# Stage one, first octet: new order of the ScalarE and VectorE set-up work (gate tanh, ones copy, split of the key weights) around the first token tiles

A Trainium2 kernel in raw Bass, reviewed for correctness before it was run.

## The reference

~~~python
import numpy as np
import jax
import jax.numpy as jnp
def _softmax(x, axis=-1):
    return jax.nn.softmax(x, axis=axis)
def _gelu(x):
    return jax.nn.gelu(x, approximate=True)
def _silu(x):
    return jax.nn.silu(x)
def _sigmoid(x):
    return jax.nn.sigmoid(x)
def _layernorm(x, axis=-1, eps=1e-05):
    m = jnp.mean(x, axis=axis, keepdims=True)
    v = jnp.var(x, axis=axis, keepdims=True)
    return (x - m) / jnp.sqrt(v + eps)
def _scatter_add(tgt, idx, src, axis=0):
    return tgt.at[idx].add(src)
def _segment_sum(src, seg, n):
    return jax.ops.segment_sum(src, seg, n)
kernel_name = 'mk_flamingo_gated_d1_seqx_r8_0db9f5'
def setup_inputs(seed: int=0):
    np.random.seed(seed)
    _w = jnp.asarray
    def _rec_inputs():
        import jax
        import jax.numpy as jnp
        _rk = jax.random.key(seed)
        x = -0.0005207 + 1.001 * jax.random.normal(jax.random.fold_in(_rk, 1), (32, 64, 512), jnp.float32)
        _lenS = 64 - jax.random.randint(jax.random.fold_in(_rk, 7), (32,), 0, max(1, 64 // 4) + 1, jnp.int32)
        _lenS2 = 64 - jax.random.randint(jax.random.fold_in(_rk, 8), (32,), 0, max(1, 64 // 4) + 1, jnp.int32)
        _ctx_4096P = jax.random.normal(jax.random.fold_in(_rk, 11), (32, 16, 512), jnp.float32)
        _ctx_4096c = jax.random.dirichlet(jax.random.fold_in(_rk, 511), 0.3 * jnp.ones((16,), jnp.float32), (32, 64))
        _ctx_4096t = jnp.einsum('bsk,bkd->bsd', _ctx_4096c, _ctx_4096P)
        _ctx_4096t = _ctx_4096t * jax.lax.rsqrt(jnp.mean(jnp.square(_ctx_4096t)) + 1e-12) * 0.953939
        ctx_4096 = -0.00010331 + 0.999899 * (_ctx_4096t + 0.3 * jax.random.normal(jax.random.fold_in(_rk, 611), (32, 64, 512), jnp.float32))
        _g = jax.random.normal(jax.random.fold_in(_rk, 9001), (2, 1), jnp.float32)
        _g = jnp.sign(_g) * jnp.maximum(jnp.abs(_g), 1.0) + (_g == 0) * 1.0
        g_xattn = _g[0]
        g_ffn = _g[1]
        return (x, ctx_4096, g_xattn, g_ffn)
    x, ctx_4096, g_xattn, g_ffn = _rec_inputs()
    def _L0_xattn_setup():
        import jax, jax.numpy as jnp
        import numpy as np
        import math
        HIDDEN = 512
        N_HEADS = 32
        HEAD_DIM = 128
        N_KV_HEADS = 4
        N_GROUPS = N_HEADS // N_KV_HEADS
        key = jax.random.key(seed)
        ks = jax.random.split(key, 6)
        B, NL, S = (8, 64, 512)
        latents = jax.random.normal(ks[0], (B, NL, HIDDEN), dtype=jnp.float32)
        context = jax.random.normal(ks[1], (B, S, HIDDEN), dtype=jnp.float32)
        scale = 1.0 / math.sqrt(HIDDEN)
        Wq = jax.random.normal(ks[2], (HIDDEN, N_HEADS * HEAD_DIM), dtype=jnp.float32) * scale
        Wk = jax.random.normal(ks[3], (HIDDEN, N_KV_HEADS * HEAD_DIM), dtype=jnp.float32) * scale
        Wv = jax.random.normal(ks[4], (HIDDEN, N_KV_HEADS * HEAD_DIM), dtype=jnp.float32) * scale
        Wo = jax.random.normal(ks[5], (N_HEADS * HEAD_DIM, HIDDEN), dtype=jnp.float32) * scale
        return {'latents': latents, 'context': context, 'Wq': Wq, 'Wk': Wk, 'Wv': Wv, 'Wo': Wo}
    _L0_xattn_all = _L0_xattn_setup()
    _L0_xattn_in = {k: v for k, v in _L0_xattn_all.items() if k in ('Wq', 'Wk', 'Wv', 'Wo')}
    del _L0_xattn_all
    def _L0_ffn_setup():
        import jax, jax.numpy as jnp
        import numpy as np
        DIM = 512
        INTER = 128
        E = 16
        GROUPS = 4
        LIM = 2
        K = 2
        SHARED_INTER = 2 * INTER
        SCALE = 1.0
        key = jax.random.key(seed)
        ks = jax.random.split(key, 16)
        def n(k, shape, s=0.02):
            return jax.random.normal(k, shape, jnp.float32) * s
        return {'x': jax.random.normal(ks[0], (1, 256, DIM), jnp.float32), 'router_w': n(ks[1], (DIM, E)), 'router_b': n(ks[2], (E,)), 'router_bias': n(ks[3], (E,), 1.0), 'ew1': n(ks[4], (E, DIM, INTER)), 'eb1': n(ks[5], (E, INTER)), 'ew2': n(ks[6], (E, DIM, INTER)), 'eb2': n(ks[7], (E, INTER)), 'ew3': n(ks[8], (E, INTER, DIM)), 'eb3': n(ks[9], (E, DIM)), 'sw1': n(ks[10], (DIM, SHARED_INTER)), 'sb1': n(ks[11], (SHARED_INTER,)), 'sw2': n(ks[12], (DIM, SHARED_INTER)), 'sb2': n(ks[13], (SHARED_INTER,)), 'sw3': n(ks[14], (SHARED_INTER, DIM)), 'sb3': n(ks[15], (DIM,))}
    _L0_ffn_all = _L0_ffn_setup()
    _L0_ffn_in = {k: v for k, v in _L0_ffn_all.items() if k in ('router_w', 'router_b', 'router_bias', 'ew1', 'eb1', 'ew2', 'eb2', 'ew3', 'eb3', 'sw1', 'sb1', 'sw2', 'sb2', 'sw3', 'sb3')}
    del _L0_ffn_all
    return {'x': x, 'ctx_4096': ctx_4096, 'g_xattn': g_xattn, 'g_ffn': g_ffn, 'L0_xattn_Wq': _L0_xattn_in['Wq'], 'L0_xattn_Wk': _L0_xattn_in['Wk'], 'L0_xattn_Wv': _L0_xattn_in['Wv'], 'L0_xattn_Wo': _L0_xattn_in['Wo'], 'L0_ffn_router_w': _L0_ffn_in['router_w'], 'L0_ffn_router_b': _L0_ffn_in['router_b'], 'L0_ffn_router_bias': _L0_ffn_in['router_bias'], 'L0_ffn_ew1': _L0_ffn_in['ew1'], 'L0_ffn_eb1': _L0_ffn_in['eb1'], 'L0_ffn_ew2': _L0_ffn_in['ew2'], 'L0_ffn_eb2': _L0_ffn_in['eb2'], 'L0_ffn_ew3': _L0_ffn_in['ew3'], 'L0_ffn_eb3': _L0_ffn_in['eb3'], 'L0_ffn_sw1': _L0_ffn_in['sw1'], 'L0_ffn_sb1': _L0_ffn_in['sb1'], 'L0_ffn_sw2': _L0_ffn_in['sw2'], 'L0_ffn_sb2': _L0_ffn_in['sb2'], 'L0_ffn_sw3': _L0_ffn_in['sw3'], 'L0_ffn_sb3': _L0_ffn_in['sb3']}
def reference(x, ctx_4096, g_xattn, g_ffn, L0_xattn_Wq, L0_xattn_Wk, L0_xattn_Wv, L0_xattn_Wo, L0_ffn_router_w, L0_ffn_router_b, L0_ffn_router_bias, L0_ffn_ew1, L0_ffn_eb1, L0_ffn_ew2, L0_ffn_eb2, L0_ffn_ew3, L0_ffn_eb3, L0_ffn_sw1, L0_ffn_sb1, L0_ffn_sw2, L0_ffn_sb2, L0_ffn_sw3, L0_ffn_sb3):
    import jax
    import jax.numpy as jnp
    def _L0_xattn_ref(latents, context, Wq, Wk, Wv, Wo):
        import jax, jax.numpy as jnp
        import numpy as np
        import math
        HIDDEN = 512
        N_HEADS = 32
        HEAD_DIM = 128
        N_KV_HEADS = 4
        N_GROUPS = N_HEADS // N_KV_HEADS
        b, q_len, _ = latents.shape
        kv_len = q_len + context.shape[1]
        hidden_states = jnp.concatenate([context, latents], axis=1)
        q = (latents @ Wq).reshape(b, q_len, N_KV_HEADS, N_GROUPS, HEAD_DIM)
        k = (hidden_states @ Wk).reshape(b, kv_len, N_KV_HEADS, HEAD_DIM)
        v = (hidden_states @ Wv).reshape(b, kv_len, N_KV_HEADS, HEAD_DIM)
        scale = 1.0 / math.sqrt(HEAD_DIM)
        scores = jnp.einsum('bqhgd,bkhd->bhgqk', q, k) * scale
        attn = jax.nn.softmax(scores.astype(jnp.float32), axis=-1).astype(q.dtype)
        out = jnp.einsum('bhgqk,bkhd->bqhgd', attn, v)
        out = out.reshape(b, q_len, N_HEADS * HEAD_DIM)
        return out @ Wo
    def _L0_ffn_ref(x, router_w, router_b, router_bias, ew1, eb1, ew2, eb2, ew3, eb3, sw1, sb1, sw2, sb2, sw3, sb3):
        import jax, jax.numpy as jnp
        import numpy as np
        DIM = 512
        INTER = 128
        E = 16
        GROUPS = 4
        LIM = 2
        K = 2
        SHARED_INTER = 2 * INTER
        SCALE = 1.0
        shape = x.shape
        xt = x.reshape(-1, DIM)
        T = xt.shape[0]
        logits = xt @ router_w + router_b
        scores = jax.nn.softmax(logits.astype(jnp.float32), axis=-1) + router_bias
        g = scores.reshape(T, GROUPS, E // GROUPS)
        _, gidx = jax.lax.top_k(g.max(axis=-1), LIM)
        keep = jnp.zeros((T, GROUPS), bool).at[jnp.arange(T)[:, None], gidx].set(True)
        masked = jnp.where(keep[:, :, None], g, -jnp.inf).reshape(T, E)
        _, idx = jax.lax.top_k(masked, K)
        vals = (jnp.take_along_axis(scores, idx, axis=1) * SCALE).astype(x.dtype)
        gate = jnp.zeros((T, E), x.dtype).at[jnp.arange(T)[:, None], idx].add(vals)
        def step(y, p):
            w1, b1, w2, b2, w3, b3, ge = p
            h = jax.nn.silu(xt @ w1 + b1) * (xt @ w2 + b2)
            return (y + ge[:, None] * (h @ w3 + b3), None)
        y, _ = jax.lax.scan(step, jnp.zeros_like(xt), (ew1, eb1, ew2, eb2, ew3, eb3, gate.T))
        z = jax.nn.silu(xt @ sw1 + sb1) * (xt @ sw2 + sb2) @ sw3 + sb3
        return (y + z).reshape(shape)
    x = x + jnp.tanh(g_xattn[0]) * _L0_xattn_ref(_layernorm(x, axis=-1), ctx_4096, L0_xattn_Wq, L0_xattn_Wk, L0_xattn_Wv, L0_xattn_Wo)
    x = x + jnp.tanh(g_ffn[0]) * _L0_ffn_ref(_layernorm(x, axis=-1), L0_ffn_router_w, L0_ffn_router_b, L0_ffn_router_bias, L0_ffn_ew1, L0_ffn_eb1, L0_ffn_ew2, L0_ffn_eb2, L0_ffn_ew3, L0_ffn_eb3, L0_ffn_sw1, L0_ffn_sb1, L0_ffn_sw2, L0_ffn_sb2, L0_ffn_sw3, L0_ffn_sb3)
    return x
_drawn_inputs = setup_inputs
def setup_inputs(seed=0):
    import zlib
    import numpy as np
    out = dict(_drawn_inputs(seed))
    spreads = {}
    factors = {'L0_ffn_router_w': 8.0,
     'L0_ffn_router_b': 64.0,
     'L0_ffn_eb1': 8.0,
     'L0_ffn_eb2': 8.0,
     'L0_ffn_sb1': 42.677,
     'L0_ffn_sb2': 41.825,
     'L0_ffn_sb3': 3.61}
    for name, (base, spread) in spreads.items():
        noise = np.random.default_rng([zlib.crc32(name.encode()), seed]).standard_normal(out[name].shape)
        drawn = base * np.exp(spread * noise) if base else spread * noise
        out[name] = jnp.asarray(drawn.astype(out[name].dtype))
    for name, factor in factors.items():
        out[name] = (out[name] * factor).astype(out[name].dtype)
    return out
~~~

## The kernel before

This version passed the check below.

Parts that the change does not touch are left out, as marked.

~~~python
from contextlib import ExitStack
import numpy as np
import concourse.bass as bass
import concourse.mybir as mybir
from concourse.alu_op_type import AluOpType as ALU
ACT = mybir.ActivationFunctionType
AX = mybir.AxisListType
F32 = mybir.dt.float32
F32R = mybir.dt.float32r
P = 128
BATCH = 32
SQ = 64
SC = 64
D = 512
C = D // P
DH = 128
NKV = 4
HG = 8
T = BATCH * SQ
TILES = T // P
OCTETS = T // 512
QUADS = T // 256
QB = 4
KEYS = SQ + SC
E = 16
GROUPS = 4
INTER = 128
EPS = 1e-5
SCALE = DH ** -0.5
LOWEST = -3.0e38
class Buffers:
    def __init__(self, nc, stack):
        self.nc, self.stack = nc, stack
    def sb(self, name, shape, dt=F32):
        return self.stack.enter_context(self.nc.sbuf_tensor(name, shape, dt))
    def ps(self, name, shape, dt=F32):
        return self.stack.enter_context(self.nc.psum_tensor(name, shape, dt))
    def sem(self, name):
        return self.stack.enter_context(self.nc.semaphore(name))
def f32(ap):
    return ap.bitcast(F32)
def first(i):
    return isinstance(i, int) and i == 0
def three_pass(pe, out, w_hi, w_lo, x_hi, x_lo, first, last):
    pe.matmul(out, w_hi, x_hi, start=first, stop=False)
    pe.matmul(out, w_lo, x_hi, start=False, stop=False)
    return pe.matmul(out, w_hi, x_lo, start=False, stop=last)
def stage_one(nc, a, common, scratch):
    y, ident, ones_r = common["y"], common["ident"], common["ones_r"]
    gain_attn, gain_ffn = common["gain_attn"], common["gain_ffn"]
    with ExitStack() as stack:
        b = Buffers(nc, stack)
        ctx_raw = b.sb("ctx_raw", [P, 4, D])
        kv_raw = b.sb("kv_raw", [P, 2, C, D])
        wk_hi = b.sb("wk_hi", [P, C, D], F32R)
        wk_lo = b.sb("wk_lo", [P, C, D], F32R)
        wv_hi = b.sb("wv_hi", [P, C, D], F32R)
        wv_lo = b.sb("wv_lo", [P, C, D], F32R)
        tok_hi = b.sb("tok_hi", [P, 2, C, 512], F32R)
        tok_lo = b.sb("tok_lo", [P, 2, C, 512], F32R)
        k_out = [b.sb(f"k_out{i}", [P, 2, 2, QB, KEYS], F32R) for i in range(2)]
        v_out = [b.sb(f"v_out{i}", [P, NKV, 2, DH], F32R) for i in range(2)]
        normed = [b.sb(f"normed{i}", [P, D]) for i in range(2)]
        stats = b.sb("stats", [P, TILES, 6])
        mean_var = b.sb("mean_var", [P, TILES, 2])
        std = b.sb("std", [P, TILES])
        rstd = b.sb("rstd", [P, TILES])
        gates = b.sb("gates", [P, 2])
        eps = b.sb("eps", [P, 1])
        ones = b.sb("ones", [P, P])
        ps_t = [b.ps(f"ps_t{i}", [P, C, P]) for i in range(2)]
        ps_a = [b.ps(f"ps_a{i}", [P, 512]) for i in range(2)]
        x_in = b.sem("x_in")
        ctx_in = b.sem("ctx_in")
        kv_in = b.sem("kv_in")
        gates_in = b.sem("gates_in")
        consts_made = b.sem("consts_made")
        ones_copied = b.sem("ones_copied")
        gains_made = b.sem("gains_made")
        stats_made = b.sem("stats_made")
        meanvar_made = b.sem("meanvar_made")
        std_made = b.sem("std_made")
        rstd_made = b.sem("rstd_made")
        normed_made = b.sem("normed_made")
        kv_hi_made = b.sem("kv_hi_made")
        kv_lo_made = b.sem("kv_lo_made")
        transposed = b.sem("transposed")
        tok_hi_made = b.sem("tok_hi_made")
        tok_lo_made = b.sem("tok_lo_made")
        projected = b.sem("projected")
        out_hi_made = b.sem("out_hi_made")
        out_lo_made = b.sem("out_lo_made")
        k_stored = [b.sem(f"k_stored{i}") for i in range(2)]
        v_stored = [b.sem(f"v_stored{i}") for i in range(2)]
        x_stored = b.sem("x_stored")
        x_v = a["x"].rearrange("b s d -> (b s) d").rearrange("(o i p) d -> o p i d", i=4, p=P)
        ctx_v = a["ctx_4096"].rearrange("b s d -> (b s) d").rearrange("(o i p) d -> o p i d", i=4, p=P)
        UNITS = 8
        JOBS = 16
        block = stack.enter_context(nc.Block())
        @block.sync
        def _(sp):
            sp.dma_start(kv_raw[:, 0], a["L0_xattn_Wv"].rearrange("(c p) n -> p c n", p=P)).then_inc(kv_in, 16)
            sp.dma_start(ctx_raw[:], ctx_v[0]).then_inc(ctx_in, 16)
            sp.dma_start(y[:, 0:4, :], x_v[0]).then_inc(x_in, 16)
            sp.wait_ge(kv_in, 16)
            sp.dma_start(kv_raw[:, 1], a["L0_xattn_Wk"].rearrange("(c p) n -> p c n", p=P)).then_inc(kv_in, 16)
            for o in range(1, OCTETS):
                sp.wait_ge(x_in, 16 * o)
                sp.dma_start(y[:, 4 * o:4 * o + 4, :], x_v[o]).then_inc(x_in, 16)
            def octet(o, more):
                for u in range(UNITS):
                    src, i = u % 2, u // 2
                    if u == 7:
                        if more:
                            sp.wait_ge(transposed, UNITS * o + 7)
                            sp.dma_start(ctx_raw[:], ctx_v[o + 1]).then_inc(ctx_in, 16)
                    sp.wait_ge(out_lo_made, JOBS * o + u + 1)
                    for bb in range(2):
                        batch = (i % 2) * 2 + bb
                        dst = scratch["v"][:, 2 * o + i // 2, src * 64:src * 64 + 64, batch]
                        sp.dma_start(dst.rearrange("g t h d -> t g (h d)"),
                                     f32(v_out[u % 2][64 * bb:64 * bb + 64]).rearrange("t g h d -> t g (h d)")
                                     ).then_inc(v_stored[u % 2], 16)
                for half in range(2):
                    for s, tok in enumerate((tok_hi, tok_lo)):
                        sp.dma_start(scratch["x"][2 * o + half, :, s],
                                     f32(tok[:, 1, :, 256 * half:256 * half + 256])).then_inc(x_stored, 16)
                for g in range(NKV):
                    sp.wait_ge(out_lo_made, JOBS * o + UNITS + 2 * g + 2)
                    sp.dma_start(scratch["k"][g, bass.ds(2 * o, 2)].rearrange("q p n -> p q n"),
                                 f32(k_out[g % 2][:]).rearrange("p q h b k -> p q (h b k)")
                                 ).then_inc(k_stored[g % 2], 16)
            with sp.Fori(0, OCTETS - 1) as o:
                octet(o, True)
            octet(OCTETS - 1, False)
            for i in range(2):
                sp.wait_ge(k_stored[i], 16 * OCTETS * NKV // 2)
                sp.wait_ge(v_stored[i], 16 * OCTETS * UNITS)
            sp.wait_ge(x_stored, 16 * 4 * OCTETS)
        @block.gpsimd
        def _(pool):
            pool.memset(ident[:], 0.0).then_inc(consts_made, 1)
            pool.memset(ones[:], 1.0).then_inc(consts_made, 1)
            pool.memset(eps[:], EPS).then_inc(consts_made, 1)
            pool.wait_ge(consts_made, 3)
            pool.affine_select(out=ident[:], in_=ident[:], compare_op=ALU.not_equal, fill=1.0, base=0,
                               pattern=[[-1, P]], channel_multiplier=1).then_inc(consts_made, 1)
            for i, name in enumerate(("g_xattn", "g_ffn")):
                src = a[name].rearrange("(a b) -> a b", a=1).to_broadcast([P, 1])
                pool.dma_start(gates[:, i:i + 1], src).then_inc(gates_in, 16)
        @block.scalar
        def _(act):
            def std_of(lo, hi):
                act.wait_ge(meanvar_made, hi)
                act.activation(std[:, lo:hi], mean_var[:, lo:hi, 1], ACT.Sqrt, bias=eps[:]).then_inc(std_made, 1)
            def split_hi(i, hi):
                act.wait_ge(kv_in, 16 * (i + 1))
                act.activation(hi[:], kv_raw[:, i], ACT.Copy).then_inc(kv_hi_made, 1)
            split_hi(0, wv_hi)
            act.wait_ge(consts_made, 4)
            act.wait_ge(gates_in, 32)
            act.activation(gain_attn[:], gates[:, 0:1], ACT.Tanh).then_inc(gains_made, 1)
            act.activation(gain_ffn[:], gates[:, 1:2], ACT.Tanh).then_inc(gains_made, 1)
            act.activation(ones_r[:], ones[:], ACT.Copy).then_inc(ones_copied, 1)
            def octet(o):
                def tok(u):
                    src, i = u % 2, u // 2
                    act.wait_ge(transposed, UNITS * o + u + 1)
                    if u == 0 and not first(o):
                        act.wait_ge(x_stored, 64 * o)
                    act.activation(tok_hi[:, src, :, i * P:(i + 1) * P], ps_t[u % 2][:],
                                   ACT.Copy).then_inc(tok_hi_made, 1)
                def v_job(u):
                    act.wait_ge(projected, JOBS * o + u + 1)
                    if not (first(o) and u < 2):
                        act.wait_ge(v_stored[u % 2], 32 * (4 * o + u // 2))
                    act.activation(v_out[u % 2][:, :, 0, :], ps_a[u % 2][:].rearrange("p (g d) -> p g d", g=NKV),
                                   ACT.Copy).then_inc(out_hi_made, 1)
                tok(0)
                if first(o):
                    std_of(0, 4)
                for u in range(1, UNITS):
                    tok(u)
                    v_job(u - 1)
                    if first(o) and u == 3:
                        split_hi(1, wk_hi)
                v_job(UNITS - 1)
                if first(o):
                    std_of(4, TILES)
                for g in range(NKV):
                    for src in range(2):
                        job = UNITS + 2 * g + src
                        act.wait_ge(projected, JOBS * o + job + 1)
                        if src == 0 and not (first(o) and g < 2):
                            act.wait_ge(k_stored[g % 2], 16 * (2 * o + g // 2))
                        act.activation(k_out[g % 2][:, :, 0, :, 64 * src:64 * src + 64],
                                       ps_a[job % 2][:].rearrange("p (q b t) -> p q b t", q=2, b=QB),
                                       ACT.Copy).then_inc(out_hi_made, 1)
            octet(0)
            with act.Fori(1, OCTETS) as o:
                octet(o)
        @block.vector
        def _(dve):
            def stats_of(lo, hi):
                for n in range(lo, hi):
                    dve.bn_stats(stats[:, n, :], y[:, n, :]).then_inc(stats_made, 1)
                for n in range(lo, hi):
                    dve.wait_ge(stats_made, n + 1)
                    dve.bn_aggr(mean_var[:, n, :], stats[:, n, :]).then_inc(meanvar_made, 1)
            def rstd_of(lo, hi, count):
                dve.wait_ge(std_made, count)
                dve.reciprocal(rstd[:, lo:hi], std[:, lo:hi]).then_inc(rstd_made, 1)
            def split_low(i, lo, hi):
                dve.wait_ge(kv_hi_made, i + 1)
                dve.tensor_tensor(lo[:], kv_raw[:, i], f32(hi[:]), ALU.subtract).then_inc(kv_lo_made, 1)
            def normalise(o, i):
                if not (first(o) and i < 2):
                    dve.wait_ge(transposed, UNITS * o + 2 * i - 2)
                n = 4 * o + i
                n = slice(n, n + 1) if first(o) else bass.ds(n, 1)
                dve.tensor_scalar(normed[i % 2][:], y[:, n, :].squeeze(1), mean_var[:, n, 0],
                                  rstd[:, n], ALU.subtract, ALU.mult).then_inc(normed_made, 1)
            def octet(o):
                def tok_low(u):
                    src, i = u % 2, u // 2
                    dve.wait_ge(tok_hi_made, UNITS * o + u + 1)
                    dve.tensor_tensor(tok_lo[:, src, :, i * P:(i + 1) * P], ps_t[u % 2][:],
                                      f32(tok_hi[:, src, :, i * P:(i + 1) * P]),
                                      ALU.subtract).then_inc(tok_lo_made, 1)
                def v_low(u):
                    dve.wait_ge(out_hi_made, JOBS * o + u + 1)
                    dve.tensor_tensor(v_out[u % 2][:, :, 1, :], ps_a[u % 2][:].rearrange("p (g d) -> p g d", g=NKV),
                                      f32(v_out[u % 2][:, :, 0, :]), ALU.subtract).then_inc(out_lo_made, 1)
                if first(o):
                    split_low(0, wv_lo, wv_hi)
                    tok_low(0)
                    dve.wait_ge(x_in, 16)
                    stats_of(0, 4)
                    rstd_of(0, 4, 1)
                    dve.wait_ge(rstd_made, 1)
                normalise(o, 0)
                normalise(o, 1)
                if not first(o):
                    tok_low(0)
                for u in range(1, UNITS):
                    tok_low(u)
                    if u in (1, 3):
                        normalise(o, 2 + u // 2)
                    v_low(u - 1)
                    if first(o) and u < 7:
                        if u % 2:
                            dve.wait_ge(x_in, 16 * (u // 2 + 2))
                        stats_of(2 + 2 * u, 4 + 2 * u)
                    if first(o) and u == 3:
                        split_low(1, wk_lo, wk_hi)
                v_low(UNITS - 1)
                if first(o):
                    rstd_of(4, TILES, 2)
                    dve.wait_ge(rstd_made, 2)
                for g in range(NKV):
                    for src in range(2):
                        job = UNITS + 2 * g + src
                        keys = slice(64 * src, 64 * src + 64)
                        dve.wait_ge(out_hi_made, JOBS * o + job + 1)
                        for q in range(2):
                            last = dve.tensor_tensor(
                                k_out[g % 2][:, q, 1, :, keys],
                                ps_a[job % 2][:, 256 * q:256 * q + 256].rearrange("p (b t) -> p b t", b=QB),
                                f32(k_out[g % 2][:, q, 0, :, keys]), ALU.subtract)
                        last.then_inc(out_lo_made, 1)
            octet(0)
            with dve.Fori(1, OCTETS) as o:
                octet(o)
        @block.tensor
        def _(pe):
            pe.wait_ge(consts_made, 4)
            def octet(o):
                def transposes(u):
                    src, i = u % 2, u // 2
                    if u == 0:
                        pe.wait_ge(ctx_in, 16 * (o + 1))
                    if src == 1:
                        pe.wait_ge(normed_made, 4 * o + i + 1)
                    if not (first(o) and u < 2):
                        pe.wait_ge(tok_lo_made, UNITS * o + u - 1)
                    tile = normed[i % 2] if src else ctx_raw[:, i, :]
                    for c in range(C):
                        last = pe.transpose(ps_t[u % 2][:, c, :], tile[:, c * P:(c + 1) * P], ident[:])
                    last.then_inc(transposed, 1)
                def free_ps_a(job):
                    if not (first(o) and job < 2):
                        pe.wait_ge(out_lo_made, JOBS * o + job - 1)
                def v_job(u):
                    src, i = u % 2, u // 2
                    if first(o) and u == 0:
                        pe.wait_ge(kv_lo_made, 1)
                    pe.wait_ge(tok_lo_made, UNITS * o + u + 1)
                    free_ps_a(u)
                    for c in range(C):
                        t = slice(i * P, (i + 1) * P)
                        last = three_pass(pe, ps_a[u % 2][:], tok_hi[:, src, c, t], tok_lo[:, src, c, t],
                                          wv_hi[:, c, :], wv_lo[:, c, :], c == 0, c == C - 1)
                    last.then_inc(projected, 1)
                transposes(0)
                if first(o):
                    v_job(0)
                for u in range(1, UNITS):
                    transposes(u)
                    if not (first(o) and u == 1):
                        v_job(u - 1)
                v_job(UNITS - 1)
                if first(o):
                    pe.wait_ge(kv_lo_made, 2)
                for g in range(NKV):
                    for src in range(2):
                        job = UNITS + 2 * g + src
                        free_ps_a(job)
                        for c in range(C):
                            n = slice(g * DH, (g + 1) * DH)
                            last = three_pass(pe, ps_a[job % 2][:], wk_hi[:, c, n], wk_lo[:, c, n],
                                              tok_hi[:, src, c, :], tok_lo[:, src, c, :], c == 0, c == C - 1)
                        last.then_inc(projected, 1)
            octet(0)
            with pe.Fori(1, OCTETS) as o:
                octet(o)
def over_octets(eng, octet):
    octet(0, 0, 0)
    with eng.Fori(1, 3) as t:
        octet(t, t, 0)
    with eng.Fori(1, NKV) as g:
        octet(4 * g - 1, 3, g)
        octet(4 * g, 0, g)
        with eng.Fori(1, 3) as o:
            octet(4 * g + o, o, g)
    octet(15, 3, NKV)
STEPS = NKV * BATCH
class Step:
    def __init__(self, t, j):
        self.t, self.j = t, j
        self.m = 8 * t + j
        plain = isinstance(t, int)
        self.pv = not plain or 2 <= self.m < STEPS + 2
        self.exp = not plain or 1 <= self.m < STEPS + 1
        self.scores = not plain or self.m < STEPS
        self.quad = 2 * t + 1 + j // 4
        self.query = not plain or self.quad < STEPS // 4
        self.out = not plain or 4 <= self.m < STEPS + 4
        self.pair = 4 * t - 2 + j // 2
        self.add = j % 2 == 0 and (not plain or self.m >= 6)
        self.pair_parity = (j // 2) % 2
    def at_least(self, m):
        return not isinstance(self.t, int) or self.m >= m
def stage_two(nc, a, common, scratch):
    y, ones_r, gain = common["y"], common["ones_r"], common["gain_attn"]
    with ExitStack() as stack:
        b = Buffers(nc, stack)
        wq_hi = b.sb("wq_hi", [P, C, HG * DH], F32R)
        wq_lo = b.sb("wq_lo", [P, C, HG * DH], F32R)
        wo_hi = b.sb("wo_hi", [P, HG, D], F32R)
        wo_lo = b.sb("wo_lo", [P, HG, D], F32R)
        w_raw = [b.sb(f"w_raw{i}", [P, 1024]) for i in range(2)]
        xt = [b.sb(f"xt{i}", [P, 2, C, 256], F32R) for i in range(2)]
        kt = [b.sb(f"kt{i}", [P, 2, QB, KEYS], F32R) for i in range(2)]
        vt = [b.sb(f"vt{i}", [KEYS, QB, 2, DH], F32R) for i in range(2)]
        q_hi = [b.sb(f"q_hi{i}", [P, HG, 256], F32R) for i in range(2)]
# ... lines 367 to 414 left out
        PIECES = 8
        def piece_raw(i):
            shape = dict(c=C) if i < 4 else dict(c=2)
            return w_raw[i % 2][:].rearrange("p (c n) -> p c n", **shape)
        def piece_of(w_q, w_o, i):
            return w_q[:, :, 256 * i:256 * i + 256] if i < 4 else w_o[:, 2 * i - 8:2 * i - 6, :]
        def splits_at(t, o, j):
            if isinstance(t, int):
                return [4 + j] if t == 0 and j < 4 else []
            if isinstance(o, int) and o == 3 and 1 <= j <= 4:
                return [j - 1]
            if isinstance(o, int) and o == 0 and j in (3, 4):
                return [4, 5] if j == 3 else [6, 7]
            return []
        PER_OCTET = scratch["slots_x"].shape[0] // (STEPS // 8 * P)
# ... lines 430 to 432 left out
        def _(sp):
            def load_piece(g, i):
                if not (first(g) and i < 2):
                    sp.wait_ge(w_lo_made, PIECES * g + i - 1)
                src = wq_v[g, :, :, 256 * i:256 * i + 256] if i < 4 else wo_v[g, :, 2 * i - 8:2 * i - 6, :]
                sp.dma_start(piece_raw(i), src).then_inc(raw_in[i % 2], 16)
            def load_xt(quad_in_head, parity):
# ... lines 440 to 453 left out
            def octet(t, o, g):
                for half in range(2):
# ... lines 456 to 458 left out
                    wraps = isinstance(o, int) and o == 3 and half == 1
                    next_quad = 0 if wraps else 2 * o + half + 1
                    head = g - 1 if isinstance(o, int) and o == 3 and not wraps else g
                    after = (2 * o + half + 2) % 8 if isinstance(o, int) else 2 * o + half + 2
                    if not (isinstance(t, int) and q + 2 >= QUADS * NKV):
                        sp.wait_ge(queries, 4 * q + 4)
                        load_xt(after, half)
                    if not first(q):
                        sp.wait_ge(scored, 4 * q)
                    load_kt(head, next_quad, 1 - half)
                    if not first(q):
                        sp.wait_ge(weighted, 4 * q)
                    load_vt(head, next_quad, 1 - half)
# ... lines 472 to 477 left out
                    if half == 0 and isinstance(o, int) and o == 0 and not isinstance(t, int):
                        load_piece(g, 6)
                        load_piece(g, 7)
                if first(t):
                    sp.wait_ge(col_made, 2)
                sp.dma_start(slots_v[t], zeros[:].to_broadcast([P, PER_OCTET, D])).then_inc(cleared, 16)
# ... lines 484 to 503 left out
        def _(act):
            def split_piece(g, i):
                act.wait_ge(raw_in[i % 2], 16 * (4 * g + i // 2 + 1))
                if not first(g):
                    if i < 4:
                        act.wait_ge(queries, 32 * g - 4 + i + 1)
                    else:
                        act.wait_ge(halves, 32 * g - 1 + (i - 4) // 2)
                act.activation(piece_of(wq_hi, wo_hi, i), piece_raw(i), ACT.Copy).then_inc(w_hi_made, 1)
            def query_hi(quad, quad_parity, p):
                act.wait_ge(queries, 4 * quad + p + 1)
                if p == 0 and not (isinstance(quad, int) and quad < 2):
                    act.wait_ge(scored, 4 * quad - 4)
                act.activation(q_hi[quad_parity][:, 2 * p:2 * p + 2, :],
                               ps_q[p % 2][:].rearrange("p (h t) -> p h t", h=2),
                               ACT.Copy).then_inc(q_hi_made, 1)
            def step(s, o, g):
                m, j = s.m, s.j
# ... lines 522 to 528 left out
                if s.scores:
                    act.wait_ge(scored, m + 1)
                    if s.at_least(2):
                        act.wait_ge(p_lo_made, m - 1)
                    act.activation(s_sb[j % 2][:], ps_s[j % 2][:], ACT.Copy).then_inc(scores_copied, 1)
                if s.pv:
                    act.wait_ge(o_made, m - 1)
# ... lines 536 to 538 left out
                    act.activation(o_hi[1 - s.pair_parity][:, :, token], o_sb[:],
                                   ACT.Copy).then_inc(o_hi_made, 1)
                if s.query:
                    query_hi(s.quad, (1 + j // 4) % 2, j % 4)
# ... lines 543 to 553 left out
        def _(dve):
# ... lines 555 to 568 left out
            def step(s, o, g):
                m, j = s.m, s.j
                if s.add:
                    tile = 4 * o - 3 + j // 2
                    add_pair(s, tile % TILES if isinstance(tile, int) else tile)
                if s.exp:
                    r = (j + 1) % 2
# ... lines 576 to 612 left out
        def _(pe):
# ... lines 614 to 621 left out
            def step(s, o, g):
                t, m, j = s.t, s.m, s.j
                last_octet = isinstance(o, int) and o == 3
                if s.pv:
# ... lines 626 to 630 left out
                    if s.at_least(3):
                        pe.wait_ge(sums_read, m - 2)
                    pe.matmul(ps_sum[:], ones_r[:], p_hi[r][:], start=True, stop=False)
                    pe.matmul(ps_sum[:], ones_r[:], p_lo[r][:], start=False, stop=True).then_inc(summed, 1)
                    if s.at_least(4):
                        pe.wait_ge(o_made, m - 3)
# ... lines 637 to 680 left out
SLOT = 256
SLOTS = (2 * T + E * (SLOT - 1)) // SLOT
ROOM = -(-SLOTS // 2) * 2
class SharedHalf:
# ... lines 685 to 710 left out
    def act_split(self, act):
        act.wait_ge(self.raw_in, 48)
        act.activation(self.w_hi[:], self.w_raw, ACT.Copy).then_inc(self.w_hi_made, 1)
    def act_job(self, act, o):
        r = o % 2
# ... lines 716 to 721 left out
        if o >= 2:
            act.wait_ge(self.down_done, 4 * o - 4)
        act.activation(self.h_hi[r][:], self.h_sb[r], ACT.Copy).then_inc(self.h_hi_made, 1)
    def dve_split(self, dve):
        dve.wait_ge(self.w_hi_made, 1)
# ... lines 727 to 783 left out
def route(nc, a, common, scratch, moe):
    y, ident, gain, ones_r = common["y"], common["ident"], common["gain_ffn"], common["ones_r"]
    x_hi, x_lo = moe["x_hi"], moe["x_lo"]
    with ExitStack() as stack:
# ... lines 788 to 813 left out
        mask = b.sb("mask", [P, TILES, E], F32R)
        gates = b.sb("gates3", [P, TILES, E + 1])
        gates_hi = [b.sb(f"gates_hi{i}", [E + 1, 512], F32R) for i in range(2)]
        gates_lo = [b.sb(f"gates_lo{i}", [E + 1, 512], F32R) for i in range(2)]
# ... lines 818 to 850 left out
        small_in = b.sem("small_in")
        consts_made = b.sem("consts3_made")
        stats_made = b.sem("stats3_made")
        meanvar_made = b.sem("meanvar3_made")
# ... lines 855 to 892 left out
        SMALL = 16 * len(small)
# ... lines 894 to 902 left out
        def _(pool):
            def iota(dst, step, base=0, per_partition=0):
                pool.iota(dst, pattern=[[step, dst.shape[1]]], base=base, channel_multiplier=per_partition,
                          allow_small_or_imprecise_dtypes=True).then_inc(consts_made, 1)
            pool.memset(eps[:], EPS).then_inc(consts_made, 1)
            iota(order[:], -1, base=E)
            iota(thresholds[:], SLOT)
            iota(slot_numbers[:], 1)
            iota(partition[:], 1, per_partition=1)
            pool.memset(earlier[:], 1.0).then_inc(consts_made, 1)
            pool.memset(before[:], 1.0).then_inc(consts_made, 1)
            pool.wait_ge(consts_made, 7)
            pool.affine_select(out=earlier[:], in_=earlier[:], compare_op=ALU.is_gt, fill=0.0, base=0,
                               pattern=[[1, P]], channel_multiplier=-1).then_inc(consts_made, 1)
            pool.affine_select(out=before[:], in_=before[:], compare_op=ALU.is_gt, fill=0.0, base=0,
                               pattern=[[1, E], [-1, E]], channel_multiplier=0).then_inc(consts_made, 1)
            pool.wait_ge(rows_made, 1)
            for n in range(TILES):
# ... lines 921 to 927 left out
        def _(act):
            act.wait_ge(small_in, SMALL)
            for hi, _, raw in splits:
                act.activation(hi[:], raw[:], ACT.Copy).then_inc(small_hi_made, 1)
            act.wait_ge(consts_made, 9)
            act.activation(earlier_r[:], earlier[:], ACT.Copy).then_inc(small_hi_made, 1)
            def x_high(n):
                act.wait_ge(transposed, n + 1)
                act.activation(x_hi[:, :, n * P:(n + 1) * P], ps_t[n % 2], ACT.Copy).then_inc(x_hi_made, 1)
            def std_of(o):
                act.wait_ge(meanvar_made, 4 * o + 4)
# ... lines 939 to 958 left out
            for i in range(4):
                act.wait_ge(gates_turned, i + 1)
                if i >= 2:
                    act.wait_ge(b3_done, 4 * (i - 1))
                act.activation(gates_hi[i % 2][:], ps_g[i % 2][0:E + 1, :], ACT.Copy).then_inc(gates_hi_made, 1)
            for o in range(1, OCTETS):
                shared.act_job(act, o)
        @block.vector
        def _(dve):
# ... lines 968 to 1055 left out
            dve.wait_ge(mask_made, 1)
            dve.tensor_tensor(gates[:, :, 0:E], scores[:], f32(mask[:]), ALU.mult).then_inc(gates_made, 1)
            link(dve.memset(row[:], 1.0))
            dve.tensor_scalar(gates[:, :, E:E + 1], row[:].unsqueeze(2), gain[:], None, ALU.mult).then_inc(gates_made, 1)
            shared.dve_h(dve, 0)
            dve.wait_ge(ranked, 1)
# ... lines 1062 to 1106 left out
        def _(pe):
# ... lines 1108 to 1142 left out
            pe.matmul(ps_rank[:, 0:TILES * E], earlier_r[:], masks, start=True, stop=True)
            pe.matmul(ps_rank[:, TILES * E:2 * TILES * E], ones_r[:], masks, start=True, stop=True).then_inc(ranked, 1)
            shared.pe_up(pe, 1)
            def turn_gates(i):
                for n in range(4 * i, 4 * i + 4):
                    last = pe.transpose(ps_g[i % 2][0:E + 1, (n % 4) * P:(n % 4 + 1) * P], gates[:, n, :], ident[:])
                last.then_inc(gates_turned, 1)
            pe.wait_ge(gates_made, 2)
# ... lines 1151 to 1176 left out
def experts(nc, a, common, scratch, moe, out):
    y, ident, gain = common["y"], common["ident"], common["gain_ffn"]
    with ExitStack() as stack:
        b = Buffers(nc, stack)
# ... lines 1181 to 1215 left out
        ROWS = len(row_bufs)
# ... lines 1217 to 1222 left out
        LAST = SLOTS - 1
# ... lines 1224 to 1235 left out
        def _(sp):
# ... lines 1237 to 1240 left out
            def load_w(s, r):
                if late(s, 2):
                    sp.wait_ge(w_up_lo_made, s - 1)
                    sp.wait_ge(w_down_lo_made, s - 1)
                column = slice(s, s + 1) if isinstance(s, int) else bass.ds(s, 1)
                e = sp.value_load(moe["slot_expert"][0:1, column], min_val=0, max_val=E - 1)
                for i, name in enumerate(("L0_ffn_ew1", "L0_ffn_ew2")):
# ... lines 1248 to 1279 left out
        def _(act):
            def xs_high(s, r):
                for half in range(2):
                    act.wait_ge(turned, 2 * s + half + 1)
                    if late(s, 2):
                        act.wait_ge(up_done, s - 1)
                    act.activation(xs_hi[r][:, :, P * half:P * half + P], ps_t[half], ACT.Copy).then_inc(xs_hi_made, 1)
            def w_up_high(s, r):
                act.wait_ge(w_in[r], 24 * (s - r) + 48)
                if late(s, 2):
                    act.wait_ge(up_done, s - 1)
                act.activation(w_hi[r][:, 0:2], w_raw[r][:, 0:2], ACT.Copy).then_inc(w_up_hi_made, 1)
            def w_down_high(s, r):
                if late(s, 2):
                    act.wait_ge(down_done, 2 * s - 2)
                act.activation(w_hi[r][:, 2], w_raw[r][:, 2], ACT.Copy).then_inc(w_down_hi_made, 1)
            def evacuate(s, r):
                for half in range(2):
                    act.wait_ge(down_done, 2 * s + half + 1)
                    if late(s, 2):
                        act.wait_ge(y_stored[r], 8 * (s - r))
                    act.activation(y_out[r][:, half], ps_down[2 * r + half][:], ACT.Copy).then_inc(y_out_made, 1)
            def slot(s, r):
                if not (isinstance(s, int) and s == LAST):
# ... lines 1304 to 1310 left out
                if late(s, 2):
                    act.wait_ge(down_done, 2 * s - 2)
                act.activation(h_hi[r][:], h_sb[r][:], ACT.Copy).then_inc(h_hi_made, 1)
                if late(s, 1):
                    evacuate(s - 1, 1 - r)
# ... lines 1316 to 1326 left out
        def _(dve):
# ... lines 1328 to 1333 left out
            def w_up_low(s, r):
                dve.wait_ge(w_up_hi_made, s + 1)
                dve.tensor_tensor(w_lo[r][:, 0:2], w_raw[r][:, 0:2], f32(w_hi[r][:, 0:2]), ALU.subtract)
                column = slice(s, s + 1) if isinstance(s, int) else bass.ds(s, 1)
                dve.tensor_copy(biases[r][:], moe["slot_bias"][:, :, column].rearrange("p i a -> p (i a)")
                                ).then_inc(w_up_lo_made, 1)
# ... lines 1340 to 1424 left out
INS = ['x', 'ctx_4096', 'g_xattn', 'g_ffn', 'L0_xattn_Wq', 'L0_xattn_Wk', 'L0_xattn_Wv', 'L0_xattn_Wo',
# ... lines 1426 to 1428 left out
def program(nc, a, out):
    scratch = {
        "x": nc.dram_tensor("x_scratch", (QUADS, P, 2, C, 256), F32, kind="Internal").ap(),
        "k": nc.dram_tensor("k_scratch", (NKV, QUADS, P, 2 * QB * KEYS), F32, kind="Internal").ap(),
        "v": nc.dram_tensor("v_scratch", (NKV, QUADS, KEYS, QB, 2, DH), F32, kind="Internal").ap(),
        "slots_x": nc.dram_tensor("slots_x", (ROOM * SLOT, D), F32, kind="Internal").ap(),
        "slots_y": nc.dram_tensor("slots_y", (SLOTS * SLOT, D), F32, kind="Internal").ap(),
    }
    with ExitStack() as stack:
        b = Buffers(nc, stack)
        common = {
            "y": b.sb("y", [P, TILES, D]),
            "ident": b.sb("ident", [P, P]),
            "ones_r": b.sb("ones_r", [P, P], F32R),
            "gain_attn": b.sb("gain_attn", [P, 1]),
            "gain_ffn": b.sb("gain_ffn", [P, 1]),
        }
        stage_one(nc, a, common, scratch)
        stage_two(nc, a, common, scratch)
        stage_three(nc, a, common, scratch, out)
def kernel(**inputs):
# ... lines 1450 to 1453 left out
    for name in INS:
        arr = np.ascontiguousarray(inputs[name])
        arrays[f"in_{name}"] = arr
        args[name] = nc.dram_tensor(f"in_{name}", arr.shape, mybir.dt.from_np(arr.dtype),
                                    kind="ExternalInput").ap()
    out = nc.dram_tensor("out_0", (BATCH, SQ, D), F32, kind="ExternalOutput").ap()
# ... lines 1460 to 1463 left out
~~~

## The change

The change shortens the start of stage one. ScalarE no longer waits for the constants and gates before it evacuates the first transposed context tile; the tanh gains and the rounded copy of the ones matrix move behind `tok(0)`, next to the first square root. The hi/lo split of Wk moves from the middle of the first octet's unit loop to just before it, on both ScalarE and VectorE, so that the loop keeps a regular rhythm. The work itself and the steady-state octets stay the same.

~~~diff
--- before.py
+++ after.py
@@ -157,13 +157,8 @@
             def split_hi(i, hi):
                 act.wait_ge(kv_in, 16 * (i + 1))
                 act.activation(hi[:], kv_raw[:, i], ACT.Copy).then_inc(kv_hi_made, 1)
             split_hi(0, wv_hi)
-            act.wait_ge(consts_made, 4)
-            act.wait_ge(gates_in, 32)
-            act.activation(gain_attn[:], gates[:, 0:1], ACT.Tanh).then_inc(gains_made, 1)
-            act.activation(gain_ffn[:], gates[:, 1:2], ACT.Tanh).then_inc(gains_made, 1)
-            act.activation(ones_r[:], ones[:], ACT.Copy).then_inc(ones_copied, 1)
             def octet(o):
                 def tok(u):
                     src, i = u % 2, u // 2
                     act.wait_ge(transposed, UNITS * o + u + 1)
@@ -178,14 +173,18 @@
                     act.activation(v_out[u % 2][:, :, 0, :], ps_a[u % 2][:].rearrange("p (g d) -> p g d", g=NKV),
                                    ACT.Copy).then_inc(out_hi_made, 1)
                 tok(0)
                 if first(o):
+                    act.wait_ge(consts_made, 4)
+                    act.wait_ge(gates_in, 32)
+                    act.activation(gain_attn[:], gates[:, 0:1], ACT.Tanh).then_inc(gains_made, 1)
+                    act.activation(gain_ffn[:], gates[:, 1:2], ACT.Tanh).then_inc(gains_made, 1)
+                    act.activation(ones_r[:], ones[:], ACT.Copy).then_inc(ones_copied, 1)
                     std_of(0, 4)
+                    split_hi(1, wk_hi)
                 for u in range(1, UNITS):
                     tok(u)
                     v_job(u - 1)
-                    if first(o) and u == 3:
-                        split_hi(1, wk_hi)
                 v_job(UNITS - 1)
                 if first(o):
                     std_of(4, TILES)
                 for g in range(NKV):
@@ -240,9 +239,11 @@
                     rstd_of(0, 4, 1)
                     dve.wait_ge(rstd_made, 1)
                 normalise(o, 0)
                 normalise(o, 1)
-                if not first(o):
+                if first(o):
+                    split_low(1, wk_lo, wk_hi)
+                else:
                     tok_low(0)
                 for u in range(1, UNITS):
                     tok_low(u)
                     if u in (1, 3):
@@ -251,10 +252,8 @@
                     if first(o) and u < 7:
                         if u % 2:
                             dve.wait_ge(x_in, 16 * (u // 2 + 2))
                         stats_of(2 + 2 * u, 4 + 2 * u)
-                    if first(o) and u == 3:
-                        split_low(1, wk_lo, wk_hi)
                 v_low(UNITS - 1)
                 if first(o):
                     rstd_of(4, TILES, 2)
                     dve.wait_ge(rstd_made, 2)
~~~

## The check

The check is the build for the chip, then a run in the instruction-level simulator with its race detector on. The run must end, and the outputs must be finite and agree with the reference within bounds. The ways it can end:

A. it passes
B. a data race: two accesses to the same memory (SBUF, PSUM or DRAM) that nothing orders, a PSUM bank conflict among them
C. a semaphore race: a wait that different increments can meet, or an increment or clear that is not ordered with a wait and can change what the wait sees
D. deadlock or hang: instructions wait on each other for ever, whether the build finds the cycle, the simulator stops, or the run times out
E. NaN or inf turns up in an output or on the way
F. wrong values: finite, but they differ from the reference by more than the check allows
G. a read of memory that was never written or still holds another tile's data, or an access out of bounds
H. the build refuses the kernel: no space, an operand or instruction that the hardware rules do not allow, or a check of the builder such as low-precision accumulation
I. the chip stops the program with an error

## The review, before the run

Only code run once for `octet(0)` moves. In `Fori(1, OCTETS)`, `first(o)` is false, so ScalarE goes straight from `tok(0)` to the unit loop. VectorE takes the `else` branch with `tok_low(0)`, as before.

**Deadlock (the place that deserves the least trust).** VectorE now blocks on `kv_hi_made >= 2` before `tok_low(1)`, and ScalarE blocks on gates, constants, statistics and `kv_in >= 32` before `tok(1)`. The chain is:
- PE runs `transposes(0)` on `consts_made >= 4` and `ctx_in >= 16` alone, so `transposed` reaches 1.
- ScalarE has done `split_hi(0, wv_hi)` on `kv_in >= 16`. `tok(0)` waits for `transposed >= 1` and sets `tok_hi_made` to 1.
- VectorE has done `split_low(0)`. `tok_low(0)` needs only `tok_hi_made >= 1`. Then come `x_in >= 16` and `stats_of(0, 4)`, so `meanvar_made` is 4.
- ScalarE meets `gates_in >= 32` (two Pool DMAs that wait for nothing in this loop), then `meanvar_made >= 4`, and sets `std_made` to 1.
- `split_hi(1)` needs `kv_in >= 32`. SP issues the Wk load after its own `kv_in >= 16` wait and before any wait tied to compute. `kv_hi_made` becomes 2.
- VectorE passes `rstd_of`, `normalise(0)`, `normalise(1)`, then `split_low(1)`.
- PE's `v_job(0)` needs `kv_lo_made >= 1` and `tok_lo_made >= 1`; `transposes(1)` needs `normed_made >= 1`. All of these come earlier in VectorE's order.

No edge points back. VectorE's wait on ScalarE's second split needs only `meanvar_made = 4`, which VectorE has already produced.

**Semaphore counts.** `kv_hi_made` and `kv_lo_made` still get two increments each, in order, from one engine each. PE's `wait_ge(kv_lo_made, 1)` may now see 2 already. The first increment is always the Wv split on the same in-order engine, so the meaning holds; `normed_made` is already used that way. `kv_in` is still serialised by SP's wait between the two loads. `std_made` remains 1 after `std_of(0, 4)` and 2 after `std_of(4, TILES)`. `gains_made` and `ones_copied` are waited on nowhere in stage one.

**Data ordering.** `kv_raw[:, 1]` goes from DMA to ScalarE by `kv_in >= 32`, then to VectorE by `kv_hi_made >= 2`. PE reads `wk_hi` and `wk_lo` after `pe.wait_ge(kv_lo_made, 2)`, which also covers ScalarE's write transitively. Both weight buffers are written once, so early writing overwrites nothing in use.

`eps` is read by `std_of(0, 4)`; `act.wait_ge(consts_made, 4)` stands a few lines before it. `ones` has the same cover, and `gates` has `gates_in >= 32`. `tok(0)` and `split_hi(0)` use Copy and read no Pool constant. `ones_r`, `gain_attn` and `gain_ffn` have no reader inside this block.

**Lost transitive order.** The old mid-loop wait on `kv_hi_made >= 2` also told VectorE that ScalarE had finished `v_job(2)`. Nothing needs that: `v_low(2)` waits for `out_hi_made >= 3` itself, and later units have their own waits.

**PSUM.** `ps_t[0]` is rewritten by `transposes(2)` after `tok_lo_made >= 1`. `ps_a[0]` is rewritten by `v_job(2)` after `out_lo_made >= 1`. Each hi copy precedes its low subtract by semaphore. None of these lines changed, and the moved work touches only SBUF.

**Buffers in flight.** `normalise(0, 2)` still waits for `transposed >= 2` before reusing `normed[0]`. The `x_in` thresholds 32, 48 and 64 for later statistics are unchanged.

**Numerics and build.** The operands and functions are the same. The order of Tanh, Sqrt and Copy changes only where activation table loads fall. There are no new buffers, shapes or dtypes, and the names used inside `octet` are in the enclosing scope.

Chances: A 95%, B 1.5%, C 1%, D 1%, E 0.3%, F 0.5%, G 0.3%, H 0.3%, I 0.1%.

Forecast: A

## The result

The version passed the check.

## Which parts matter

Each of these was run through the same check:

- the change without its part at lines 161 to 165 (from `act.wait_ge(consts_made, 4)`) of the kernel before: failed with a data race ("RaceCondition: Single-core race (core 0) / WRITE(gain_attn) without proper synchronization with prior op WRITE(gain_attn) which is Activation instruction #2, but this WRITE is only synchronized with Activation instructions through #0. / Prior Instruction I-298 : ACT Activation wait:S[gates_in]>=32 out=[dt.float32@gain_attn_set:[[1, 128], [1, 1]]] in=[dt.float32@gates_set:[[2, 128], [1, 1]], 0, 1, 0] func=ActivationFunctionType.Tanh  update:S[gains_made]++1")
- the change without its part at lines 182 to 183 (from `std_of(0, 4)`) of the kernel before: deadlocked ("DeadlockException: Deadlock detected! / simulate(): machine quiescent with 43 timeline(s) still parked — deadlock: /   core 0 I-1435: parked on SemWait { wait: SyncWait { sync_type: semaphore, id: 96, ant_name: Some("barrier_Pool_Activation_PE_DVE_SP_gather"), wait_mode: sem_ge_imm, wait_value: Some(4), wait_reg: None }, receive_overhead_ns: 8 }")
- the change without its part at lines 186 to 187 (from `if first(o) and u == 3:`) of the kernel before: passed the check

## Why

**Second split of Wk: VectorE's wait against ScalarE's increment.** This was the riskiest move, because VectorE now stops at `dve.wait_ge(kv_hi_made, i + 1)` with `i = 1` before it reaches `tok_low(1)`.

On ScalarE the order is `split_hi(0, wv_hi)`, `tok(0)`, the gate work, `std_of(0, 4)`, `split_hi(1, wk_hi)`, then the loop. On VectorE it is `split_low(0, wv_lo, wv_hi)`, `tok_low(0)`, `stats_of(0, 4)`, `rstd_of(0, 4, 1)`, two `normalise` calls, `split_low(1, wk_lo, wk_hi)`, then the loop. The only things ScalarE needs from VectorE before its second split are the four `meanvar_made` increments, and VectorE makes them before it waits. No cycle can form.

The run without the ScalarE additions shows what depends on this. There the `u == 3` split was deleted and nothing replaced it, so `kv_hi_made` stops at 1. VectorE waits for 2 and no increment is left in the code to supply it. That run deadlocked. The wait the tool printed is an engine-barrier semaphore, which fits an engine that had finished (by the code only Pool can) and was waiting for the stuck ones. That reading is inferred from the code.

Two nearby slips would close a real cycle (neither run):
- With `split_low(1, wk_lo, wk_hi)` before `stats_of(0, 4)`, VectorE would wait for ScalarE's second split. That split comes after `std_of(0, 4)`, which waits for VectorE's statistics.
- With only ScalarE's split left at `u == 3`, ScalarE at `u = 2` would wait in `v_job(1)` for `projected >= 2`. PE needs `tok_lo_made >= 2` for that, and VectorE would still be stopped in front of `tok_low(1)`.

**Gate gains and `ones_r`.** These are written once, after `tok(0)`. Leaving the old lines in as well gave a write-write race on `gain_attn`. ScalarE's own program order did not satisfy the detector. Between the two writes ScalarE waits only on `transposed >= 1`, `consts_made` and `gates_in`. PE's first transposes and Pool's work depend on nothing ScalarE did, so none of these waits shows that the first write has finished. The deletion at the old place is therefore required.

**Duplicate split of Wk.** Leaving the `u == 3` split in place passed, although `wk_hi` was then written twice by the same engine. The difference is a chain back to ScalarE:
- VectorE's `split_low(1, wk_lo, wk_hi)` waits for the first write and reads it.
- VectorE's later `tok_low` increments release PE.
- ScalarE's `v_job(2)`, just before the duplicate, waits for `projected >= 3`, which needs `tok_lo_made >= 3`.

PE's later reads are ordered as well. Its first key job waits for `out_lo_made >= 7`. That needs ScalarE's `v_job(6)`, which comes after the duplicate. The extra increment takes `kv_hi_made` to 3, and the only waits are for 1 and 2. This deletion removes redundant work and is not needed for correctness.

**`kv_lo_made`.** VectorE makes its two increments in order. `pe.wait_ge(kv_lo_made, 1)` may now see 2, which still implies the Wv split. `pe.wait_ge(kv_lo_made, 2)` still stands before PE's first use of `wk_hi` and `wk_lo`.

**`eps`, `ones`, `gates`.** `act.wait_ge(consts_made, 4)` and `act.wait_ge(gates_in, 32)` stand before their readers. `eps` and `ones` are covered a second time, because `tok(0)` waits for PE and PE begins with `pe.wait_ge(consts_made, 4)`.

**Not settled.** No run left out the VectorE parts, so their exact placement rests on reading the code. Nothing shown says whether the new order is faster.

## On a chip

A simulator pass does not show that the new order saves time on a chip: the Trainium skill's page "ScalarE: Activation LUTs" gives about 2.66 µs for every switch of activation table set, and the moved Tanh calls now precede the Sqrt with only the Copy into `ones_r` between them. The same page says a function missing from the active set yields wrong values with no fault and that a compiler pass normally prevents this; no chip run is shown that would confirm either point.

## The review in hindsight

The forecast was right. The deciding step was the chain under the deadlock heading, which ends "VectorE's wait on ScalarE's second split needs only `meanvar_made = 4`, which VectorE has already produced." The deadlock without the ScalarE additions fits the reading that this wait depends on the moved split; the tool's message does not name `kv_hi_made`.

"Both weight buffers are written once" closed the write-write question for `wk_hi`. For the gains, the review said that they "have no reader inside this block" and that `gains_made` is waited on nowhere in stage one. It did not spell out that they are written once, nor what orders their later readers. The first point mattered: the run with the old lines kept raced on exactly that write. The diff settles it, since the old lines are deleted. For the second, the review should have pointed to the end of the block; the tool's message names an engine barrier.

## What to carry to other kernels

When set-up work moves to another place in an engine's stream, check that the old copy is gone and that the new copy supplies every increment the other engines count on: one run here raced on a leftover copy and another deadlocked on a missing one. Where ScalarE, VectorE or Pool writes a buffer a second time, check for an explicit drain of that engine between the two writes, or for a wait between them that leads back to the first one, through the engine's own semaphore or through another engine; ScalarE's program order alone did not satisfy the race detector here. For each wait that moves earlier, list what the producing engine must receive before it can signal, and confirm that whatever of it comes from the waiting engine, directly or through other engines, is supplied before the wait.
